# A change to a kernel

A Trainium2 kernel in raw Bass. Each change is traced through the code before it is run; then its result is given, and at the end why.

## The inputs

The reference program's inputs, by name, type and shape:

~~~text
x: float32 [2500, 256]
src: int32 [40000]
dst: int32 [40000]
edge_attr_256: float32 [40000, 256]
L0_gnn_W_l_f: float32 [128, 256]
L0_gnn_b_l_f: float32 [128]
L0_gnn_W_r_f: float32 [128, 256]
L0_gnn_W_l_b: float32 [128, 256]
L0_gnn_b_l_b: float32 [128]
L0_gnn_W_r_b: float32 [128, 256]
L0_gnn_gamma: float32 [256]
L0_gnn_beta: float32 [256]
L0_mix_wq: float32 [256, 256]
L0_mix_wk: float32 [256, 256]
L0_mix_wv: float32 [256, 256]
L0_mix_wo: float32 [256, 256]
L0_mix_bo: float32 [256]
L0_mix_ln_k_g: float32 [64]
L0_mix_ln_k_b: float32 [64]
L0_mix_ln_v_g: float32 [64]
L0_mix_ln_v_b: float32 [64]
L0_ffn_router_w: float32 [8, 256]
L0_ffn_w1: float32 [8, 256, 256]
L0_ffn_b1: float32 [8, 256]
L0_ffn_w2: float32 [8, 256, 256]
L0_ffn_b2: float32 [8, 256]
L1_gnn_W1: float32 [256, 256]
L1_gnn_b1: float32 [256]
L1_gnn_W2: float32 [256, 256]
L1_gnn_b2: float32 [256]
L1_mix_Wqkv: float32 [256, 768]
L1_mix_Wout: float32 [256, 256]
L1_mix_gamma: float32 [256]
L1_ffn_W1: float32 [256, 1024]
L1_ffn_b1: float32 [1024]
L1_ffn_Wg: float32 [1024, 8]
L1_ffn_bg: float32 [8]
L1_ffn_Wd: float32 [8, 1024, 256]
L1_ffn_bd: float32 [8, 256]
~~~

## The kernel

This version passes the check below. Parts that the changes do not touch are left out, as marked.

~~~python
import math
from contextlib import ExitStack, nullcontext
import concourse.bass as bass
from concourse import mybir
F32 = mybir.dt.float32
F16 = mybir.dt.float16
BF16 = mybir.dt.bfloat16
I32 = mybir.dt.int32
I16 = mybir.dt.int16
ALU = mybir.AluOpType
ACT = mybir.ActivationFunctionType
AX = mybir.AxisListType
NODES, DIM, EDGES = 2500, 256, 40000
P = 125
TILES = NODES // P
# ... lines 16 to 19 left out
BLOCKS, SET_BLOCKS, LANE_BLOCKS = -(-EDGES // 128), 8, 2
LANE, LANES_AT_ONCE = 32, 4
SETS = -(-BLOCKS // SET_BLOCKS)
LANES = SETS * LANES_AT_ONCE
TILE_SETS, LAST_SET = 4, 3
PART_RING = 8
PART_SLACK = PART_RING - LAST_SET - 2
ATTR_RING = 8
PAIRS, SET_PAIRS = -(-BLOCKS // 2), SET_BLOCKS // 2
EARLY = [10 + 20 * n for n in range(ATTR_RING)]
EARLY_SLOTS = 13
LATER = [k for k in range(PAIRS) if k not in EARLY]
ATTR_ORDER = EARLY + LATER
# ... lines 33 to 62 left out
class Program:
# ... lines 64 to 68 left out
    def ps(self, name, shape, dtype=F32, scope=None):
        return (scope or self.ctx).enter_context(self.nc.psum_tensor(name, shape, dtype))
# ... lines 71 to 104 left out
def layer_norm(p, c, name, x, xn, xn_T, measured_before=False):
    nc = p.nc
    with ExitStack() as scope:
# ... lines 108 to 111 left out
        turned = p.ps(f"{name}_turned", [128, 4, 512], scope=scope)
# ... lines 113 to 117 left out
        with nc.Block() as block:
# ... lines 119 to 150 left out
            def _(act):
                act.wait_ge(var_ready, 1)
                nc.scalar.activation(std[:], var[:], ACT.Sqrt).then_inc(std_ready, 1)
                for t in range(TILES):
                    act.wait_ge(transposed, t + 1)
                    nc.scalar.activation(xn_T[:, :, t * P:(t + 1) * P],
                                         turned[:, t % 4, 0:KB * P].rearrange("p (k n) -> p k n", k=KB),
                                         ACT.Copy).then_inc(copied, 1)
class EdgeKeys:
    GROUPS = WINDOWS // P
    def __init__(self, p, c, A, adj, wide, scope):
# ... lines 162 to 175 left out
        def spare(dtype, *shape):
            nonlocal taken
            size = math.prod(shape)
            part = late.bitcast(dtype)[:P, taken:taken + size]
            taken += size
            return part.rearrange("p (g n) -> p g n", g=shape[0]) if len(shape) > 1 else part
# ... lines 182 to 289 left out
def neighbour_sums(p, c, A, made_first, ek, adj, x, xn, xn_T, parts, sums, row_size, w_kv):
# ... lines 291 to 295 left out
    with ExitStack() as scope:
# ... lines 297 to 309 left out
        banks = p.ps("nm_banks", [128, 8, 512], scope=scope)
        acc, turned, total, projected = banks[:P, 0:2], banks[:P, 2:4].bitcast(F16), banks[:, 4:6], banks[:P, 6:8]
# ... lines 312 to 319 left out
        projected_ready, high_ready, low_ready = sem("projected_ready"), sem("high_ready"), sem("low_ready")
# ... lines 321 to 325 left out
        with nc.Block() as block:
# ... lines 327 to 349 left out
            def _(dve):
                def build(i):
# ... lines 352 to 354 left out
                    for hot, numbers, found in ((hot_a, order, ek.places), (hot_key, key_order, ek.keys)):
                        half_row = hot.shape[-1] // 2
                        every = [128, HOTS, half_row, 2]
                        last = nc.vector.tensor_tensor(hot[:, i % RING].rearrange("p n (m two) -> p n m two", two=2),
# ... lines 359 to 367 left out
                def keep_low(t):
                    dve.wait_ge(high_ready, t + 1)
                    split = projected[:, t % 2, 0:DIM].rearrange("p (d f) -> p d f", d=2)
                    nc.vector.tensor_tensor(parts[:, t, :, HALF + 1:], split, parts[:, t, :, 0:HALF], ALU.subtract).then_inc(low_ready, 1)
                def keep_total(n):
                    dve.wait_ge(total_ready, n + 1)
                    nc.vector.tensor_copy(sums[:, n % TILES, n // TILES, :], total[:P, n % 2, 0:HALF + 1]).then_inc(total_kept, 1)
# ... lines 375 to 468 left out
            def _(pe):
# ... lines 470 to 478 left out
                def sum_sources(t, j):
# ... lines 480 to 483 left out
                    for b in range(j * BATCHES, (j + 1) * BATCHES):
                        nc.tensor.matmul(total[:P, t % 2, 0:HALF + 1], adj_T[:, t % 2, b, :], parts[:, b, 0, 0:HALF + 1],
                                         start=(b == 0), stop=False, skip_group_check=True)
                        last = nc.tensor.matmul(total[:P, t % 2, 0:HALF], adj_T[:, t % 2, b, :], parts[:, b, 0, HALF + 1:],
# ... lines 488 to 497 left out
                def project(t):
# ... lines 499 to 501 left out
                    for k in range(KB):
                        last = nc.tensor.matmul(projected[:, t % 2, 0:DIM], xn_T[:, k, t * P:(t + 1) * P], w[:, k, :],
                                                start=(k == 0), stop=(k == KB - 1))
                    last.then_inc(projected_ready, 1)
# ... lines 506 to 514 left out
                for k in range(KB):
                    for d in range(2):
                        last = nc.tensor.transpose(total[:, 0, (k * 2 + d) * HALF:(k * 2 + d + 1) * HALF],
# ... lines 518 to 547 left out
                for b in range(TILES):
                    n = TILES + b
                    pe.wait_ge(total_kept, n - 1)
                    for t in range(TILES):
                        nc.tensor.matmul(total[:P, n % 2, 0:HALF + 1], adj[:P, t, b * P:(b + 1) * P], parts[:, t, 1, 0:HALF + 1],
                                         start=(t == 0), stop=False, skip_group_check=True)
                        last = nc.tensor.matmul(total[:P, n % 2, 0:HALF], adj[:P, t, b * P:(b + 1) * P], parts[:, t, 1, HALF + 1:],
# ... lines 555 to 557 left out
            def _(act):
                def keep_window(w_):
# ... lines 560 to 563 left out
                    nc.scalar.activation(adj_T[:, t % 2, :, j * STRIP:(j + 1) * STRIP].rearrange("p b (s d) -> p b s d", s=PER_STRIP),
                                         acc[:, w_ % 2, 0:PER_STRIP * KEYS].rearrange("p (s b d) -> p b s d", s=PER_STRIP, b=TILES),
                                         ACT.Copy).then_inc(window_kept, 1)
                def keep_turned(t, j):
                    i = t * BATCHES + j
                    act.wait_ge(turn_ready, i + 1)
                    nc.scalar.activation(adj[:P, t, j * BATCH * P:(j + 1) * BATCH * P].rearrange("p (b a) -> p b a", b=BATCH),
                                         turned[:, i % 2, 0:BATCH * 128].rearrange("p (b a) -> p b a", b=BATCH)[:, :, 0:P],
                                         ACT.Copy).then_inc(turn_kept[i % 2], 1)
# ... lines 573 to 575 left out
                def keep_rows(t):
                    act.wait_ge(transposed, t + 1)
                    nc.scalar.activation(xn_T[:, :, t * P:(t + 1) * P], norm_turned[:, t % 4, 0:KB * P].rearrange("p (k n) -> p k n", k=KB),
                                         ACT.Copy).then_inc(copied, 1)
                def keep_high(t):
                    act.wait_ge(projected_ready, t + 1)
                    nc.scalar.activation(parts[:, t, :, 0:HALF], projected[:, t % 2, 0:DIM].rearrange("p (d f) -> p d f", d=2),
                                         ACT.Copy).then_inc(high_ready, 1)
                act.wait_ge(made_first.made, 2)
                nc.scalar.activation(ident[:], c.ident[:P, :P], ACT.Copy)
                root(0, *NORMS[0])
                act.wait_ge(w_turned, 1)
                nc.scalar.activation(w[:].rearrange("p k n -> p (k n)"), total[:, 0, :], ACT.Copy).then_inc(w_kept, 1)
# ... lines 589 to 604 left out
def general_sums(p, c, A, flag, parts, sums):
    nc = p.nc
    SUB, GROUP, BATCH = 2, 2, 4
    BLOCKS, GROUPS, BATCHES = EDGE_TILES // SUB, TILES // GROUP, TILES // BATCH
    W = HALF + 1
    with ExitStack() as scope:
# ... lines 611 to 621 left out
        rows = p.ps("gs_rows", [P, CHUNKS, 512], scope=scope)
        turned = p.ps("gs_turned", [P, 2, 512], F32, scope)
        bank_in = p.ps("gs_bank_in", [P, 512], scope=scope)
# ... lines 625 to 630 left out
        with nc.Block() as block:
# ... lines 632 to 738 left out
            def _(act):
                def keep_rows(t, tt):
# ... lines 741 to 743 left out
                    nc.scalar.activation(adj[:, tt, :].rearrange("p (q n) -> p q n", q=CHUNKS), rows[:, :, 0:CHUNK],
                                         ACT.Copy).then_inc(rows_copied, 1)
                def keep_sum(t):
                    act.wait_ge(in_ready, t + 1)
                    nc.scalar.activation(row(sum_in, t), bank_in[:, 0:W], ACT.Copy).then_inc(in_copied, 1)
# ... lines 749 to 757 left out
class GraphRows:
    PIECES = 2 * CHUNKS
    EARLY = 3
# ... lines 761 to 771 left out
def linear_attention(p, c, A, x, xn_T, mixer, reloaded, lanes, w_kv, own, sums, row_size, in_degree, graph_rows):
# ... lines 773 to 776 left out
    BANKS = 4
    SIDE = DIM + 1
    with ExitStack() as scope:
# ... lines 780 to 796 left out
        banks = p.ps("la_projected", [128, BANKS, 512], scope=scope)
        projected, own_banks, turned = banks[:P], banks[:, 0:2], banks[:, 2:4]
        vk = p.ps("la_vk", [128, KB, 512], scope=scope)
        product = p.ps("la_product", [128, KB, 512], scope=scope)
        sem = lambda n: p.sem("la_" + n)
        loaded, projected_ready, kept, squared, summed = sem("loaded"), sem("projected_ready"), sem("kept"), sem("squared"), sem("summed")
# ... lines 803 to 808 left out
        rows, PIECES, EARLY = graph_rows, graph_rows.PIECES, graph_rows.EARLY
        own_bank = lambda n: product[:, 1, 0:CHUNK] if n < EARLY else own_banks[:, n % 2, 0:CHUNK]
# ... lines 811 to 816 left out
        with nc.Block() as block:
# ... lines 818 to 833 left out
            def _(pe):
                def project(t):
                    if t >= BANKS:
                        pe.wait_ge(kept, t - BANKS + 1)
                        pe.wait_ge(squared, t - BANKS + 1)
                    for k in range(KB):
                        last = nc.tensor.matmul(projected[:, t % BANKS, :], xn_T[:, k, t * P:(t + 1) * P], w_kv[:, k, :],
                                                start=(k == 0), stop=(k == KB - 1))
                    last.then_inc(projected_ready, 1)
# ... lines 843 to 852 left out
                def own_part(n):
# ... lines 854 to 856 left out
                    if n == EARLY:
                        pe.wait_ge(kept, TILES)
                        pe.wait_ge(squared, TILES)
                    if 1 <= n < EARLY:
                        pe.wait_ge(rows.own_kept, n)
                    elif n >= EARLY + 2:
# ... lines 863 to 890 left out
                own_part(EARLY)
# ... lines 892 to 894 left out
                pe.wait_ge(rows.own_kept, EARLY)
# ... lines 896 to 899 left out
                own_part(EARLY + 1)
# ... lines 901 to 906 left out
                for n in range(2, PIECES):
                    turn(n)
                    if n + EARLY < PIECES:
                        own_part(n + EARLY)
# ... lines 911 to 992 left out
            def _(act):
# ... lines 994 to 1001 left out
                for t in range(TILES):
                    act.wait_ge(projected_ready, t + 1)
                    if t >= 2:
                        act.wait_ge(summed, t - 1)
                    nc.scalar.activation(square[:, t % 2, :], projected[:, t % BANKS, :], ACT.Square).then_inc(squared, 1)
                    nc.scalar.activation(by_side(t), projected[:, t % BANKS, :].rearrange("p (n d) -> p n d", n=2), ACT.Copy).then_inc(kept, 1)
# ... lines 1008 to 1017 left out
                for b in range(KB):
                    for h in range(128 // HEAD0):
                        d = slice(h * HEAD0, (h + 1) * HEAD0)
                        last = nc.scalar.activation(heads_vk[d, b, d], heads_full[d, b, d], ACT.Copy, scale=1.0 / NODES)
                last.then_inc(heads_ready, 1)
                keep_own(EARLY)
                act.wait_ge(kv_wo_ready, 1)
                nc.scalar.activation(kv_wo[:], product[:, :, 0:DIM], ACT.Copy).then_inc(kv_wo_kept, 1)
                keep_own(EARLY + 1)
                act.wait_ge(mixer_ready, 1)
                nc.scalar.activation(mixer[:], product[:, :, 0:DIM], ACT.Copy)
                for n in range(EARLY + 2, PIECES):
# ... lines 1030 to 1041 left out
def sage_and_mix(p, c, x, xn_T, graph_rows, mixer, reloaded, lanes, weights):
    nc = p.nc
    done = p.retire()
    with ExitStack() as scope:
# ... lines 1046 to 1050 left out
        products = p.ps("sg_products", [128, 4, 512], scope=scope)
        mixed = lambda t: products[:P, t % 4, 0:DIM]
        back = p.ps("sg_back", [P, 2, 512], scope=scope)
# ... lines 1054 to 1058 left out
        PIECES = 2 * CHUNKS
# ... lines 1060 to 1136 left out
class EdgeLanes:
    def __init__(self, p, A, outer):
# ... lines 1139 to 1141 left out
        self.dst_f = p.sb("el_dst_f", [128, SETS * SET_BLOCKS], F32, outer)
        self.place = p.sb("el_place", [128, LANES, LANE_BLOCKS], F32, outer)
        self.row_node = p.sb("el_row_node", [128, SETS], F32, outer)
# ... lines 1145 to 1153 left out
    def enter(self, p, scope):
        sb = lambda name, shape, dtype=F32: p.sb("el_" + name, shape, dtype, scope)
        sem = lambda name: p.sem("el_" + name)
        self.dst = sb("dst", [128, SETS * SET_BLOCKS], I32)
# ... lines 1158 to 1161 left out
        self.set_low, self.set_high = sb("set_low", [TILES, SETS]), sb("set_high", [TILES, SETS])
        self.up_i, self.up, self.down = sb("up_i", [TILES, SETS], I32), sb("up", [TILES, SETS]), sb("down", [TILES, SETS])
# ... lines 1164 to 1188 left out
    def pool_steps(self, pool):
        nc = self.nc
        nc.gpsimd.iota(self.up_i[:], [[1, SETS]], base=1, channel_multiplier=0)
# ... lines 1192 to 1194 left out
    def vector_first(self, dve):
# ... lines 1196 to 1204 left out
        chain.tick(nc.vector.tensor_scalar(self.offset_i[:], self.offset_i[:], LANE - 1, None, ALU.bitwise_and))
# ... lines 1206 to 1208 left out
        nc.vector.tensor_scalar(self.down[:], self.up[:], -1.0, float(SETS + 1), ALU.mult, ALU.add)
        nc.vector.tensor_scalar(self.limit[:], self.limit[:], float(SETS - 1), float(1 - TILE_SETS), ALU.min, ALU.add)
        chain.tick(nc.vector.tensor_scalar(self.end[:], self.start[:], float(P - 1), None, ALU.add))
    def vector_steps(self, dve):
# ... lines 1213 to 1217 left out
        for lane in range(LANES_AT_ONCE):
            mine = slice(lane * LANE, (lane + 1) * LANE)
            nc.vector.tensor_scalar(self.row_node[mine, :].unsqueeze(2), self.lane_low[mine, :].rearrange("p (s l) -> p s l", l=LANES_AT_ONCE)[:, :, lane:lane + 1],
# ... lines 1221 to 1233 left out
        nc.vector.tensor_scalar(self.spread[:], self.spread[:], float(1 - LANE), None, ALU.add)
        chain.tick(nc.vector.tensor_scalar(self.first[:], self.first[:], -1.0, float(SETS), ALU.mult, ALU.add))
# ... lines 1236 to 1242 left out
        nc.vector.tensor_scalar(self.found[:, 2:3], self.found[:, 0:1], PART_RING - 1, None, ALU.bitwise_and)
# ... lines 1244 to 1254 left out
class Gate:
    def __init__(self, p, scope, name, top, bias=None):
# ... lines 1257 to 1260 left out
        self.peak, self.total, self.place = sb("peak", [P, TILES]), sb("total", [P, TILES]), sb("place", [P, TILES])
# ... lines 1262 to 1271 left out
    def vector_steps(self, dve, logits, ready, count):
# ... lines 1273 to 1288 left out
        then(nc.vector.tensor_reduce(self.total[:], self.prob[:], AX.X, ALU.add))
        then(nc.vector.reciprocal(self.total[:], self.total[:]))
        then(nc.vector.tensor_tensor(self.prob[:], self.prob[:], over(self.total), ALU.mult))
# ... lines 1292 to 1299 left out
class Dispatch:
    def __init__(self, p, c, scope, name, top, rows=P, before=None, number=None):
# ... lines 1302 to 1306 left out
        self.earlier = sb("earlier", [P, P])
# ... lines 1308 to 1319 left out
        self.before = p.ps(f"{name}_before", [P, top, W], scope=scope) if before is None else before
        self.number = p.ps(f"{name}_number", [P, top, W], scope=scope) if number is None else number
# ... lines 1322 to 1386 left out
class Origins:
    def __init__(self, p, scope, name, top, tiles, hot_row=None, values=None):
# ... lines 1389 to 1393 left out
        self.part_i, self.part = sb("part_i", [P, 1], I32), sb("part", [P, 1])
# ... lines 1395 to 1416 left out
    def vector_first(self, dve):
# ... lines 1418 to 1421 left out
        nc.vector.tensor_copy(self.part[:], self.part_i[:])
# ... lines 1423 to 1460 left out
    def scalar_steps(self, act):
        act.wait_ge(self.tiles_hot, 1)
        self.nc.scalar.activation(self.values[:, 0], self.hot_tile[:], ACT.Copy, scale=self.part[:]).then_inc(self.parted, 1)
# ... lines 1464 to 1471 left out
def mixture(p, c, A, state, x, xn, xn_T, first_w, first_b, edge):
# ... lines 1473 to 1478 left out
    with ExitStack() as scope:
# ... lines 1480 to 1482 left out
        banks = p.ps("mx_banks", [128, 8, 512], scope=scope)
# ... lines 1484 to 1495 left out
        router = sb("router", [128, KB, LANE])
# ... lines 1497 to 1518 left out
        turn_use = lambda r: len(EARLY) + r
        mean, var, half, std, shift = (sb(n, [P, TILES]) for n in ("mean", "var", "half", "std", "shift"))
        w2 = sb("w2", [128, EXPERTS * KB * DIM])
        w1 = sb("w1", [128, EXPERTS * KB * DIM])
        work, held = banks[:, 0:WORK], banks[:P, WORK:WORK + HELD]
        staged = lambda q: (w1[:P, q * 4 * DIM:(q + 1) * 4 * DIM] if q < 4 else w2[:P, EXPERTS * KB * DIM - 4 * DIM:]).rearrange("p (t d) -> p t d", d=DIM)
# ... lines 1525 to 1527 left out
        projected, rows_kept, last_kept = sem("projected"), sem("rows_kept"), sem("last_kept")
# ... lines 1529 to 1533 left out
        with nc.Block() as block:
            @block.sync
            def _(sp):
# ... lines 1537 to 1541 left out
                for e in range(EXPERTS):
                    mine = slice(e * KB * DIM, (e + 1) * KB * DIM)
                    sp.dma_start(w1[:, mine].rearrange("p (k n) -> p k n", k=KB), by_block(A["ffn0_w1"][e])).then_inc(w_loaded, 16)
# ... lines 1545 to 1551 left out
                for i in range(ATTR_RING):
                    load_attributes(sp, A, edge.attr, edge.attr_loaded, i)
# ... lines 1554 to 1563 left out
                for i in range(ATTR_RING, len(EARLY) + ATTR_RING):
                    sp.wait_ge(work_ready, i - ATTR_RING + 1)
                    load_attributes(sp, A, edge.attr, edge.attr_loaded, i)
# ... lines 1567 to 1593 left out
            def _(pe):
# ... lines 1595 to 1628 left out
                for first, last_chunk in ((0, 4), (4, CHUNKS)):
                    for k in range(KB):
                        for q in range(first, last_chunk):
                            lane = q % 4 * LANE
                            last = nc.tensor.matmul(banks[lane:lane + LANE, 4 + q % 4, 0:CHUNK] if q < 4 else banks[0:LANE, 3, 0:CHUNK],
# ... lines 1634 to 1661 left out
                def project_early(e):
                    if e >= WORK:
                        pe.wait_ge(work_kept, e - WORK + 1)
                    project_attributes(pe, nc, edge.attr, edge.attr_loaded, first_w, work[:, e % WORK, :], e).then_inc(work_ready, 1)
                def project_rows(r):
# ... lines 1667 to 1675 left out
                    last.then_inc(projected, 1)
# ... lines 1677 to 1682 left out
                for e in range(len(EARLY)):
# ... lines 1684 to 1690 left out
            def _(act):
                for q in range(CHUNKS):
                    act.wait_ge(routed, q + 1)
                    lane = q % 4 * LANE
                    nc.scalar.activation(logits_T[:, q * CHUNK:(q + 1) * CHUNK],
                                         banks[lane:lane + EXPERTS, 4 + q % 4, 0:CHUNK] if q < 4 else banks[0:EXPERTS, 3, 0:CHUNK],
                                         ACT.Copy).then_inc(logits_kept, 1)
# ... lines 1698 to 1702 left out
                for s in range(-W_KEPT + 1, STEPS):
                    ahead = s + W_KEPT - 1
                    if ahead < STEPS:
                        if ahead >= W_KEPT:
                            act.wait_ge(up_ready, ahead - W_KEPT + 1)
                        for i in tiles_of(ahead):
                            at = i % (2 * W_KEPT)
                            experts[at] = owner(act, i)
                            nc.scalar.activation(w1_now[:, at, :], w1[:, bass.ds(experts[at] * (KB * DIM), KB * DIM)], ACT.Copy).then_inc(w1_kept, 1)
# ... lines 1712 to 1721 left out
                def keep_early(e):
                    act.wait_ge(work_ready, e + 1)
                    nc.scalar.activation(edge.early[:, e, :], work[:, e % WORK, :], ACT.Copy).then_inc(work_kept, 1)
                def keep_turned(r):
                    act.wait_ge(work_ready, turn_use(r) + 1)
                    nc.scalar.activation(xn_T[:, :, 2 * r * P:(2 * r + 2) * P],
                                         work[:, turn_use(r) % WORK, 0:KB * 2 * P].rearrange("p (k n) -> p k n", k=KB), ACT.Copy).then_inc(work_kept, 1)
                def begin_bias(r):
                    nc.scalar.activation(held[:, r % HELD, :].rearrange("p (t d) -> p t d", d=DIM),
                                         first_b[:].unsqueeze(1).broadcast_to([P, 2, DIM]), ACT.Copy).then_inc(biased, 1)
                def keep_rows(r):
                    act.wait_ge(projected, r + 1)
                    nc.scalar.activation(staged(r // 2)[:, r % 2 * 2:r % 2 * 2 + 2, :], held[:, r % HELD, :].rearrange("p (t d) -> p t d", d=DIM),
                                         ACT.Copy).then_inc(rows_kept, 1)
# ... lines 1736 to 1738 left out
                for e in range(len(EARLY)):
# ... lines 1740 to 1756 left out
            def _(dve):
# ... lines 1758 to 1766 left out
                then(nc.vector.tensor_tensor(gate.total[:], gate.best[0][:], gate.best[1][:], ALU.add))
                then(nc.vector.tensor_scalar(gate.total[:], gate.total[:], 1e-12, None, ALU.max))
                then(nc.vector.reciprocal(gate.total[:], gate.total[:]))
                for n in range(TOP):
                    then(nc.vector.tensor_tensor(gate.best[n][:], gate.best[n][:], gate.total[:], ALU.mult))
# ... lines 1772 to 1827 left out
                for r in pairs_in(CHUNKS - 1):
                    dve.wait_ge(projected, r + 1)
# ... lines 1830 to 1832 left out
def load_attributes(sp, A, attr, attr_loaded, i):
    k = ATTR_ORDER[i]
    s, j = k // SET_PAIRS, k % SET_PAIRS
    source = A["edge_attr_sets"][s][:, j * 2 * DIM:(j + 1) * 2 * DIM] if s < SETS - 1 else A["edge_attr_tail"]
    sp.dma_start(attr[:, i % ATTR_RING, 0:2 * DIM if s < SETS - 1 else DIM], source).then_inc(attr_loaded[i % ATTR_RING], 16)
def project_attributes(pe, nc, attr, attr_loaded, w, into, i):
    pe.wait_ge(attr_loaded[i % ATTR_RING], (i // ATTR_RING + 1) * 16)
    k = ATTR_ORDER[i]
    for n in range(min(2, BLOCKS - 2 * k)):
        for f in range(KB):
            last = nc.tensor.matmul(into[:, n * DIM:(n + 1) * DIM], attr[:, i % ATTR_RING, (n * KB + f) * 128:(n * KB + f + 1) * 128],
                                    w[:, f, :], start=(f == 0), stop=(f == KB - 1))
    return last
class Attention:
# ... lines 1847 to 1850 left out
    def __init__(self, p, c, x, xn, xn_T, in_degree, w, scope):
# ... lines 1852 to 1863 left out
        self.bank = p.ps("at_bank", [128, 3, 512], scope=scope)
# ... lines 1865 to 1875 left out
    def tensor(self, pe, u):
        nc, bank, xn_T, w = self.nc, self.bank, self.xn_T, self.w
# ... lines 1878 to 1918 left out
        if 0 <= n < TILES and not second:
# ... lines 1920 to 1922 left out
            for part in range(2):
                for b in range(KB):
                    last = nc.tensor.matmul(bank[:P, 0, part * DIM:(part + 1) * DIM], xn_T[:, b, tile_of(n)],
                                            w.qkv[:, b, 2 * part * DIM:(2 * part + 1) * DIM], start=(b == 0), stop=(b == KB - 1))
# ... lines 1927 to 1953 left out
        nc, x, xn, bank, w, chain = self.nc, self.x, self.xn, self.bank, self.w, self.chain
# ... lines 1955 to 2011 left out
            s6, half, mean, var = self.stats[:].rearrange("p (t k) -> p k t", k=6), self.half, self.mean, self.var
            dve.wait_ge(self.measured, TILES)
            nc.vector.tensor_tensor(half[:], s6[:, 1, :], s6[:, 4, :], ALU.subtract)
            nc.vector.tensor_tensor(mean[:], s6[:, 1, :], s6[:, 4, :], ALU.add)
            chain.tick(nc.vector.tensor_tensor(var[:], s6[:, 2, :], s6[:, 5, :], ALU.add))
            chain.wait(dve)
            nc.vector.tensor_scalar(mean[:], mean[:], 0.5, None, ALU.mult)
            chain.tick(nc.vector.scalar_tensor_tensor(half[:], half[:], 0.25, half[:], ALU.mult, ALU.mult))
            chain.wait(dve)
            chain.tick(nc.vector.scalar_tensor_tensor(var[:], var[:], 1.0 / DIM, half[:], ALU.mult, ALU.add))
            chain.wait(dve)
            nc.vector.tensor_scalar(var[:], var[:], LN_EPS, None, ALU.add).then_inc(self.var_ready, 1)
        if u == self.JOIN and h == 0:
            dve.wait_ge(self.std_ready, 1)
            inverse_root(dve, nc, chain, self.std, self.var, self.half)
        if self.JOIN <= u < self.JOIN + TILES // 2:
            tiles = (2 * (u - self.JOIN), 2 * (u - self.JOIN) + 1)
            for t in tiles:
                if h == 0:
                    chain.wait(dve)
                    nc.vector.scalar_tensor_tensor(xn[:, t, 0:DIM], xn[:, t, 0:DIM], self.mean[:, t:t + 1], w.gamma[:],
                                                   ALU.subtract, ALU.mult).then_inc(self.gained, 1)
                else:
                    dve.wait_ge(self.gained, t + 1)
                    dve.wait_ge(self.based, 2 * TILES)
                    nc.vector.scalar_tensor_tensor(x[:, t, :], xn[:, t, 0:DIM], self.std[:, t:t + 1], x[:, t, :], ALU.mult, ALU.add)
    def scalar(self, act, u, h):
        nc, xn, bank = self.nc, self.xn, self.bank
        if 1 <= u <= self.KEYS and h == 0:
            for t in (2 * u - 2, 2 * u - 1):
                act.wait_ge(self.k_ready, t // 2 + 1)
                act.wait_ge(self.based, t + 1)
                nc.scalar.activation(xn[:, t, 0:DIM], bank[:P, t % 3, 0:DIM], ACT.Copy).then_inc(self.k_kept, 1)
        t, late = divmod(u - self.PAIRS_AT - 1, 2)
        if 1 <= t <= TILES and not late and h == 0:
            act.wait_ge(self.stepped, t + 1)
            nc.scalar.activation(self.xn_T[:, :, (t - 1) * P:t * P], bank[:, 1, 0:KB * P].rearrange("p (k n) -> p k n", k=KB),
                                 ACT.Copy).then_inc(self.q_kept, 1)
        if 0 <= t < TILES:
            if not late and h == 1:
                act.wait_ge(self.q_less, t + 1)
                if t == 0:
                    act.wait_ge(self.prepared, 1)
                if t >= 2:
                    act.wait_ge(self.stepped, t)
                nc.scalar.activation(self.v[:, t % 2, :, 0:128], bank[:P, 0, DIM:2 * DIM].rearrange("p (b d) -> p b d", b=KB),
                                     ACT.Copy).then_inc(self.v_kept, 1)
                nc.scalar.activation(self.q[:], self.q[:], ACT.Exp).then_inc(self.q_exped, 1)
            if late and h == 0:
                act.wait_ge(self.k_less, t + 1)
                nc.scalar.activation(xn[:, t, 0:DIM], xn[:, t, 0:DIM], ACT.Exp).then_inc(self.k_exped, 1)
        if u == self.SCALE + 1 and h == 0:
            act.wait_ge(self.kv_turned, 1)
            for b in range(KB):
                for i in range(128 // HEAD1):
                    d = slice(i * HEAD1, (i + 1) * HEAD1)
                    last = nc.scalar.activation(self.heads_vk[d, b, d], bank[d, 1, b * 128 + i * HEAD1:b * 128 + (i + 1) * HEAD1], ACT.Copy)
            last.then_inc(self.heads_ready, 1)
        if self.OUTS < u <= self.OUTS + TILES // 2 and h == 0:
            for t in (2 * (u - self.OUTS) - 2, 2 * (u - self.OUTS) - 1):
                act.wait_ge(self.out_ready, t // 2 + 1)
                act.wait_ge(self.stepped, TILES + 1)
                nc.scalar.activation(xn[:, t, 0:DIM], bank[:P, t % 3, 0:DIM], ACT.Copy).then_inc(self.out_kept, 1)
        if u == self.NORM and h == 1:
            act.wait_ge(self.var_ready, 1)
# ... lines 2077 to 2088 stand in the diff
        gathered = sb("gathered", [128, GATHERED, DIM])
        hidden = sb("hidden", [128, HIDDEN_RING * SET_BLOCKS, DIM])
        order_i, order = sb("order_i", [128, P], I32), sb("order", [128, P])
        hot = sb("hot", [128, 2, SET_BLOCKS, LANE])
# ... lines 2093 to 2100 stand in the diff
        hot_ready, lane_summed, lane_kept = sem("hot_ready"), sem("lane_summed"), sem("lane_kept")
        tile_hot_ready, tile_summed, tile_kept = sem("tile_hot_ready"), sem("tile_summed"), sem("tile_kept")
        slots = lambda s: slice((s % HIDDEN_RING) * SET_BLOCKS, (s % HIDDEN_RING) * SET_BLOCKS + SET_BLOCKS)
        def pair_slots(k):
            at, n = slots(k // SET_PAIRS).start + 2 * (k % SET_PAIRS), len(blocks_of(k))
            return hidden[:, at:at + n, :]
        with nc.Block() as block:
            @block.sync
# ... lines 2109 to 2115 stand in the diff
                nc.gpsimd.iota(order_i[:], [[1, P]], base=0, channel_multiplier=0).then_inc(numbered, 1)
                pool.wait_ge(edge.stored, 32 * CHUNKS)
                for n in range(BLOCKS):
                    if n >= GATHERED:
                        pool.wait_ge(pre_ready, (n - GATHERED) // 2 + 1)
                    nc.gpsimd.indirect_dma_start(
                        out=gathered[:, n % GATHERED, :], out_offset=None, in_=edge.table, in_offset=bass.IndirectOffsetOnAxis(
                            ap=lanes.which[:, n:n + 1].bitcast(mybir.dt.uint32), axis=0)).then_inc(got[n % GATHERED], 16)
            @block.tensor
            def _(pe):
                def project(k):
# ... lines 2127 to 2157 stand in the diff
                for s in range(SETS):
                    for k in pairs_of(s):
                        if k in LATER:
# ... lines 2161 to 2175 stand in the diff
                    for t in tiles_after(s):
                        first = dve.value_load(lanes.firsts[0:1, t, 0:1], min_val=0, max_val=SETS - TILE_SETS)
                        if t >= 2:
                            dve.wait_ge(tile_summed, t - 1)
                        for k in range(TILE_SETS):
                            last = nc.vector.tensor_scalar(tile_hot[:, t % 2, k, :], order[:], float(t * P),
                                                           lanes.row_node[:, bass.ds(first + k, 1)], ALU.add, ALU.is_equal)
                        last.then_inc(tile_hot_ready, 1)
                dve.wait_ge(numbered, 1)
                dve.wait_ge(edge.stored, 32 * CHUNKS)
                nc.vector.tensor_copy(order[:], order_i[:]).then_inc(ordered, 1)
                dve.wait_ge(ordered, 1)
                attention.vector_first(dve)
                for s in range(SETS):
                    if s >= 2:
                        dve.wait_ge(lane_summed, s - 1)
                    at = slice(s * LANES_AT_ONCE, (s + 1) * LANES_AT_ONCE)
                    nc.vector.tensor_tensor(hot[:, s % 2], order[:, 0:LANE].unsqueeze(1).broadcast_to([128, SET_BLOCKS, LANE]),
                                            lanes.place[:, at, :].rearrange("p l b -> p (l b)").unsqueeze(2)
                                            .broadcast_to([128, SET_BLOCKS, LANE]), ALU.is_equal).then_inc(hot_ready, 1)
                    for k in pairs_of(s):
                        if s >= HIDDEN_RING and k == pairs_of(s)[0]:
                            dve.wait_ge(lane_summed, s - HIDDEN_RING + 1)
                        if k in EARLY:
# ... lines 2200 to 2206 stand in the diff
                        width, at = len(blocks_of(k)), 2 * k % GATHERED
                        nc.vector.tensor_tensor(pair_slots(k), ahead[:, 0:width, :], gathered[:, at:at + width, :],
                                                ALU.add).then_inc(pre_ready, 1)
                        if s < SETS - 1:
                            attention.vector(dve, k // 2, k % 2)
                    if s >= 1:
                        tile_hots(s - 1)
                tile_hots(SETS - 1)
            @block.scalar
            def _(act):
# ... lines 2217 to 2240 stand in the diff
def general_messages(p, c, A, lanes, w1, table, hidden_sum):
    nc = p.nc
    with ExitStack() as scope:
        sb = lambda name, shape, dtype=F32: p.sb("gm_" + name, shape, dtype, scope)
        sem = lambda n: p.sem("gm_" + n)
        order = sb("order", [128, NODES], I16)
        attr = sb("attr", [128, SET_BLOCKS * DIM])
        which = sb("which", [128, 1], I32)
        gathered, hidden = sb("gathered", [128, DIM]), sb("hidden", [128, DIM])
        hot = sb("hot", [128, TILES, P])
        projected = p.ps("gm_projected", [128, 512], scope=scope)
        total = p.ps("gm_total", [P, 4, 512], scope=scope)
        made, loaded, copied, passed, got = sem("made"), sem("loaded"), sem("copied"), sem("passed"), sem("got")
        projected_ready, pre_ready, hidden_ready = sem("projected_ready"), sem("pre_ready"), sem("hidden_ready")
        hot_ready, summed, added = sem("hot_ready"), sem("summed"), sem("added")
        flat = lambda a: a.rearrange("p a d -> p (a d)")
        with nc.Block() as block:
            @block.sync
            def _(sp):
                with only_if(sp, lanes.wide):
                    sp.sem_inc(pre_ready, 1)
                    with sp.Fori(0, SETS - 1) as s:
                        sp.wait_ge(pre_ready, s * SET_BLOCKS + 1)
                        sp.dma_start(attr[:], A["edge_attr_sets"][bass.ds(s, 1)].rearrange("a p x -> p (a x)")).then_inc(loaded, 16)
                    sp.wait_ge(pre_ready, (SETS - 1) * SET_BLOCKS + 1)
                    sp.dma_start(attr[:, 0:DIM], A["edge_attr_tail"]).then_inc(loaded, 16)
                    sp.wait_ge(loaded, SETS * 16)
            @block.gpsimd
            def _(pool):
                def gather(n, now):
                    pool.wait_ge(pre_ready, n + 1)
                    nc.gpsimd.tensor_copy(which[:], now).then_inc(copied, 1)
                    pool.wait_ge(copied, n + 1)
                    pool.sem_inc(passed, 1)
                    nc.gpsimd.indirect_dma_start(out=gathered[:], out_offset=None, in_=table, in_offset=bass.IndirectOffsetOnAxis(
                        ap=which[:].bitcast(mybir.dt.uint32), axis=0)).then_inc(got, 16)
                with only_if(pool, lanes.wide):
                    nc.gpsimd.iota(order[:], [[1, NODES]], base=0, channel_multiplier=0)
                    nc.gpsimd.memset(hidden_sum[:], 0.0).then_inc(made, 1)
                    with pool.Fori(0, BLOCKS) as n:
                        gather(n, lanes.which[:, bass.ds(n, 1)])
                    pool.wait_ge(got, BLOCKS * 16)
            @block.tensor
            def _(pe):
                def message(n, j):
                    pe.wait_ge(pre_ready, n + 1)
                    for f in range(KB):
                        last = nc.tensor.matmul(projected[:, 0:DIM], attr[:, (j * KB + f) * 128:(j * KB + f + 1) * 128], w1[:, f, :],
                                                start=(f == 0), stop=(f == KB - 1))
                    last.then_inc(projected_ready, 1)
                    pe.wait_ge(hidden_ready, n + 1)
                    for t in range(TILES):
                        pe.wait_ge(hot_ready, n * TILES + t + 1)
                        pe.wait_ge(added, n * TILES + t + 1)
                        nc.tensor.matmul(total[:, t % 4, 0:DIM], hot[:, t, :], hidden[:], start=True, stop=True).then_inc(summed, 1)
                with only_if(pe, lanes.wide):
                    with pe.Fori(0, SETS - 1) as s:
                        pe.wait_ge(loaded, s * 16 + 16)
                        for j in range(SET_BLOCKS):
                            message(s * SET_BLOCKS + j, j)
                    pe.wait_ge(loaded, SETS * 16)
                    message(BLOCKS - 1, 0)
            @block.vector
            def _(dve):
                with only_if(dve, lanes.wide):
                    dve.wait_ge(made, 1)
                    dve.sem_inc(added, 4)
                    with dve.Fori(0, BLOCKS) as n:
                        dve.wait_ge(projected_ready, n + 1)
                        dve.wait_ge(got, n * 16 + 16)
                        dve.wait_ge(summed, n * TILES + 1)
                        nc.vector.tensor_tensor(hidden[:], projected[:, 0:DIM], gathered[:], ALU.add).then_inc(pre_ready, 1)
                        for t in range(TILES):
                            nc.vector.tensor_scalar(hot[:, t, :], order[:, t * P:(t + 1) * P], lanes.dst_f[:, bass.ds(n, 1)], None,
                                                    ALU.is_equal).then_inc(hot_ready, 1)
                        for t in range(TILES):
                            dve.wait_ge(summed, n * TILES + t + 2)
                            dve.wait_ge(added, n * TILES + t + 4)
                            nc.vector.tensor_tensor(hidden_sum[:, t, :], total[:, t % 4, 0:DIM], hidden_sum[:, t, :],
# ... lines 2320 to 2327 left out
def node_messages(p, c, x, hidden_sum, w):
    nc = p.nc
    done = p.retire()
    with ExitStack() as scope:
        sum_T = p.sb("ms_sum_T", [128, 2, KB * P], scope=scope)
        outs = p.ps("ms_outs", [P, 4, 512], scope=scope)
        turned = p.ps("ms_turned", [128, 2, 512], scope=scope)
        sum_turned, sum_copied, message_ready, added = (p.sem("ms_sum_turned"), p.sem("ms_sum_copied"), p.sem("ms_message_ready"),
                                                        p.sem("ms_added"))
        with nc.Block() as block:
# ... lines 2338 to 2341 left out
            def _(pe):
                def turn(t):
                    if t >= 2:
                        pe.wait_ge(sum_copied, t - 1)
                    for b in range(KB):
                        last = nc.tensor.transpose(turned[:, t % 2, b * P:(b + 1) * P],
                                                   hidden_sum[:, t, b * 128:(b + 1) * 128], c.ident[:P, :P])
# ... lines 2349 to 2362 left out
            def _(act):
                for t in range(TILES):
# ... lines 2365 to 2367 left out
                    nc.scalar.activation(sum_T[:, t % 2, :], turned[:, t % 2, 0:KB * P], ACT.Copy).then_inc(sum_copied, 1)
# ... lines 2369 to 2395 left out
class EdgeInputs:
    def __init__(self, p, A, scope):
        self.table = p.nc.dram_tensor("edge_table", [NODES, DIM], F32).ap()
        self.attr = p.sb("em_attr", [128, ATTR_RING, 2 * DIM], scope=scope)
        self.early = p.sb("em_early", [128, EARLY_SLOTS, 2 * DIM], scope=scope)
        self.attr_loaded = [p.sem(f"em_attr_loaded{u}", False) for u in range(ATTR_RING)]
        self.stored, self.weights = p.sem("em_stored", False), EdgeWeights(p, A, scope)
def layer1(p, c, A, x, xn, xn_T, lanes, in_degree, w1, edge):
    done = p.retire()
    w = edge.weights
    with ExitStack() as scope:
        hidden_sum = p.sb("hidden_sum", [P, TILES, DIM], scope=scope)
        with ExitStack() as edges:
            attention = Attention(p, c, x, xn, xn_T, in_degree, w, edges)
            edge_messages(p, c, A, lanes, w1, edge, hidden_sum, attention, done)
            p.reuse(done)
        general_messages(p, c, A, lanes, w1, edge.table, hidden_sum)
        node_messages(p, c, x, hidden_sum, w)
def norm_and_one_expert(p, c, A, state, x, xn, xn_T_flat, out):
# ... lines 2415 to 2419 left out
    with ExitStack() as scope:
# ... lines 2421 to 2423 left out
        banks = p.ps("oe_banks", [128, 8, 512], scope=scope)
# ... lines 2425 to 2433 left out
        w1 = sb("w1", [128, KB, HIDDEN])
        wg = sb("wg", [128, HB, LANE])
# ... lines 2436 to 2466 left out
        with nc.Block() as block:
            @block.sync
            def _(sp):
                sp.dma_start(w1[:], by_block(A["ffn1_W1"])).then_inc(w1_loaded, 16)
# ... lines 2471 to 2488 left out
            def _(pool):
                nc.gpsimd.memset(fold[:], 0.0).then_inc(folded, 1)
                for lane in range(LANES_AT_ONCE):
                    pool.wait_ge(folded, lane + 1)
                    nc.gpsimd.affine_select(out=fold[:], in_=fold[:], compare_op=ALU.not_equal, fill=1.0, base=-lane * LANE,
# ... lines 2494 to 2518 left out
            def _(pe):
# ... lines 2520 to 2526 left out
                def raise_up(q):
                    pe.wait_ge(norm_kept, 4 * (q + 1))
                    for m in range(HB):
# ... lines 2530 to 2532 left out
                        for k in range(KB):
                            last = nc.tensor.matmul(up[:, i % 2, 0:CHUNK], w1[:, k, m * 128:(m + 1) * 128],
# ... lines 2535 to 2539 left out
                def gate_lanes(q):
# ... lines 2541 to 2543 left out
                    for m in range(HB):
                        lane = m % LANES_AT_ONCE * LANE
                        last = nc.tensor.matmul(gated_bank[lane:lane + LANE, 0:CHUNK], wg[:, m, :], hidden[:, q % 2, m, :],
# ... lines 2547 to 2613 left out
            def _(act):
                def keep_norm(t):
                    act.wait_ge(norm_turned, t + 1)
                    nc.scalar.activation(xn_T[:, :, t * P:(t + 1) * P], turned[:, t % 4, 0:KB * P].rearrange("p (k n) -> p k n", k=KB),
                                         ACT.Copy).then_inc(norm_kept, 1)
# ... lines 2619 to 2630 left out
                def keep_logits(q):
# ... lines 2632 to 2634 left out
                    nc.scalar.activation(logits_T[:, q % 2, :], gated_bank[:, 0:CHUNK], ACT.Copy).then_inc(logits_kept, 1)
                def keep_hidden(t):
                    act.wait_ge(tabled[t % STAGES], t // STAGES * 32)
                    for half in range(2):
                        n = 2 * t + half
                        act.wait_ge(turn_ready, n + 1)
                        nc.scalar.activation(stage(t)[:, 2 * half:2 * half + 2, :],
                                             turned[:P, n % 4, :].rearrange("p (m d) -> p m d", m=2), ACT.Copy).then_inc(kept_by_act, 1)
# ... lines 2643 to 2657 left out
                for i in range(TILED):
# ... lines 2659 to 2661 left out
                    nc.scalar.activation(rows_T[:, i % 4, 0:512], turned[:, i % 2 * 2, :], ACT.Copy).then_inc(low_kept, 1)
# ... lines 2663 to 2769 left out
def laid_out(i):
# ... lines 2771 to 2774 left out
    attr = np.concatenate([keep(i["edge_attr_256"]), np.zeros((BLOCKS * 128 - EDGES, DIM), np.float32)])
    blocks = attr.reshape(BLOCKS, 128, KB, 128).transpose(0, 3, 2, 1).reshape(BLOCKS, 128, DIM)
    a = {
# ... lines 2778 to 2787 left out
        "edge_attr_sets": np.ascontiguousarray(blocks[:-1].reshape(SETS - 1, SET_BLOCKS, 128, DIM).transpose(0, 2, 1, 3))
        .reshape(SETS - 1, 128, -1),
# ... lines 2790 to 2818 left out
~~~

## The check

Each version is built for the chip and then run in the instruction-level simulator with its race detector on. The run must end, and the outputs must be finite and agree with the reference within bounds. A version can fail by a data race, a semaphore race, a deadlock, NaN or inf, wrong values, a read of memory that it has not written, or a refusal by the build. The simulator fills memory that was never written with NaN and refuses most reads of bytes that still belong to an earlier tile. The race detector takes semaphore waits and drains, with what follows from them, as order. Queue order serves between TensorE's matmuls and transposes, except in the row-tile case below; on another engine it does not order a compute instruction's write after an earlier compute instruction's read, whatever the distance. It also counts as data races, when nothing orders them, two engines on one PSUM bank and 32-partition quadrant, reads included; two matmuls from different row tiles of one tiling mode into one bank and quadrant; and two Pool instructions in which different Q7 cores both read or both write the same 16 partitions, the cores being counted from each operand's start partition. A wait on an engine's compute instruction covers its earlier compute instructions. Most reads of SBUF or PSUM bytes last written under another tensor's name are refused, padding included.

## Change 1, to the kernel above

~~~diff
--- before.py
+++ after.py
@@ -2077,12 +2077,13 @@
             nc.scalar.activation(self.std[:], self.var[:], ACT.Sqrt).then_inc(self.std_ready, 1)
 def edge_messages(p, c, A, lanes, w1, edge, hidden_sum, attention, done):
     nc = p.nc
-    GATHERED, HIDDEN_RING, BANKS = 12, 2, 3
+    GATHERED, HIDDEN_RING, BANKS = 12, 2, 4
     attr, attr_loaded = edge.attr, edge.attr_loaded
     pairs_of = lambda s: range(s * SET_PAIRS, min((s + 1) * SET_PAIRS, PAIRS))
     blocks_of = lambda k: range(2 * k, min(2 * k + 2, BLOCKS))
     last_set = lambda t: min(SETS - 1, 2 * t + LAST_SET)
     tiles_after = lambda s: [t for t in range(TILES) if last_set(t) == s]
+    tiles_until = lambda s: len([t for t in range(TILES) if last_set(t) <= s])
     with ExitStack() as scope:
         sb = lambda name, shape, dtype=F32: p.sb("em_" + name, shape, dtype, scope)
         sem = lambda n, recycled=True: p.sem("em_" + n, recycled)
@@ -2093,8 +2094,8 @@
         tile_hot = sb("tile_hot", [128, 2, TILE_SETS, P])
         part = sb("part", [128, PART_RING + TILE_SETS - 1, DIM])
         projected = p.ps("em_projected", [128, BANKS, 2, DIM], scope=scope)
-        lane_sum = p.ps("em_lane_sum", [128, 512], scope=scope)
-        total = p.ps("em_total", [P, 512], scope=scope)
+        set_sums = p.ps("em_set_sums", [128, 2, DIM], scope=scope)
+        lane_sum, total = set_sums[:, 0], set_sums[:P, 1]
         got = [sem(f"got{u}", False) for u in range(GATHERED)]
         numbered, ordered = sem("numbered"), sem("ordered")
         projected_ready, pre_ready, hidden_ready = sem("projected_ready"), sem("pre_ready"), sem("hidden_ready")
@@ -2109,7 +2110,7 @@
             def _(sp):
                 clear(sp, done)
                 for i in range(len(EARLY) + ATTR_RING, PAIRS):
-                    sp.wait_ge(projected_ready, i - len(EARLY) - ATTR_RING + 1)
+                    sp.wait_ge(projected_ready, LATER[i - len(EARLY) - ATTR_RING] // 2 + 1)
                     load_attributes(sp, A, attr, attr_loaded, i)
             @block.gpsimd
             def _(pool):
@@ -2127,31 +2128,34 @@
                     r = LATER.index(k)
                     if r >= BANKS:
                         pe.wait_ge(pre_ready, LATER[r - BANKS] + 1)
-                    project_attributes(pe, nc, attr, attr_loaded, w1, projected[:, r % BANKS].rearrange("p n d -> p (n d)"),
-                                       len(EARLY) + r).then_inc(projected_ready, 1)
+                    last = project_attributes(pe, nc, attr, attr_loaded, w1, projected[:, r % BANKS].rearrange("p n d -> p (n d)"), len(EARLY) + r)
+                    if k % 2 or k + 1 not in LATER:
+                        last.then_inc(projected_ready, 1)
                 def sum_lanes(s):
                     pe.wait_ge(hot_ready, s + 1)
                     pe.wait_ge(hidden_ready, pairs_of(s)[-1] + 1)
                     if s >= 1:
                         pe.wait_ge(lane_kept, s)
+                    if tiles_until(s - 1):
+                        pe.wait_ge(tile_kept, tiles_until(s - 1))
                     for b in range(LANE_BLOCKS):
                         for lane in range(LANES_AT_ONCE):
                             n = lane * LANE_BLOCKS + b
                             if s * SET_BLOCKS + n < BLOCKS:
                                 alone = s * SET_BLOCKS + n + 1 == BLOCKS
-                                last = nc.tensor.matmul(lane_sum[lane * LANE:(lane + 1) * LANE, 0:DIM], hot[:, s % 2, n, :],
+                                last = nc.tensor.matmul(lane_sum[lane * LANE:(lane + 1) * LANE, :], hot[:, s % 2, n, :],
                                                         hidden[:, slots(s).start + n, :], start=(b == 0),
                                                         stop=(b == LANE_BLOCKS - 1 or alone))
                     last.then_inc(lane_summed, 1)
-                def sum_tiles(s):
+                def sum_tiles(s, lanes_summed):
                     for t in tiles_after(s):
                         first = pe.value_load(lanes.firsts[0:1, t, 2:3], min_val=0, max_val=PART_RING - 1)
-                        pe.wait_ge(lane_kept, s + 1)
+                        pe.wait_ge(lane_kept, lanes_summed)
                         pe.wait_ge(tile_hot_ready, t + 1)
                         if t >= 1:
                             pe.wait_ge(tile_kept, t)
                         for k in range(TILE_SETS):
-                            last = nc.tensor.matmul(total[:, 0:DIM], tile_hot[:, t % 2, k, :],
+                            last = nc.tensor.matmul(total, tile_hot[:, t % 2, k, :],
                                                     part[:, bass.ds(first + k, 1), :].rearrange("p a d -> p (a d)"),
                                                     start=(k == 0), stop=(k == TILE_SETS - 1))
                         last.then_inc(tile_summed, 1)
@@ -2161,15 +2165,15 @@
                             project(k)
                         if k % SET_PAIRS == 1:
                             attention.tensor(pe, 2 * s)
+                        if s >= 2 and k == pairs_of(s)[:2][-1]:
+                            sum_tiles(s - 2, s - 1)
                     if s >= 1:
                         sum_lanes(s - 1)
-                    if s >= 2:
-                        sum_tiles(s - 2)
                     if s < SETS - 1:
                         attention.tensor(pe, 2 * s + 1)
                 sum_lanes(SETS - 1)
-                sum_tiles(SETS - 2)
-                sum_tiles(SETS - 1)
+                for s in (SETS - 2, SETS - 1):
+                    sum_tiles(s, SETS)
             @block.vector
             def _(dve):
                 def tile_hots(s):
@@ -2200,7 +2204,7 @@
                             ahead = edge.early[:, EARLY.index(k), :].rearrange("p (n d) -> p n d", d=DIM)
                         else:
                             r = LATER.index(k)
-                            dve.wait_ge(projected_ready, r + 1)
+                            dve.wait_ge(projected_ready, k // 2 + 1)
                             ahead = projected[:, r % BANKS]
                         for n in blocks_of(k):
                             dve.wait_ge(got[n % GATHERED], 16 * (n // GATHERED + 1))
@@ -2217,24 +2221,24 @@
                 def keep_lanes(s):
                     act.wait_ge(lane_summed, s + 1)
                     if s % PART_RING < TILE_SETS - 1:
-                        nc.scalar.activation(part[:, PART_RING + s % PART_RING, :], lane_sum[:, 0:DIM], ACT.Copy)
-                    nc.scalar.activation(part[:, s % PART_RING, :], lane_sum[:, 0:DIM], ACT.Copy).then_inc(lane_kept, 1)
+                        nc.scalar.activation(part[:, PART_RING + s % PART_RING, :], lane_sum, ACT.Copy)
+                    nc.scalar.activation(part[:, s % PART_RING, :], lane_sum, ACT.Copy).then_inc(lane_kept, 1)
                 def keep_tiles(s):
                     for t in tiles_after(s):
                         act.wait_ge(tile_summed, t + 1)
-                        nc.scalar.activation(hidden_sum[:, t, :], total[:, 0:DIM], ACT.Copy).then_inc(tile_kept, 1)
+                        nc.scalar.activation(hidden_sum[:, t, :], total, ACT.Copy).then_inc(tile_kept, 1)
                 for s in range(SETS):
                     for k in pairs_of(s):
                         act.wait_ge(pre_ready, k + 1)
                         nc.scalar.activation(pair_slots(k), pair_slots(k), ACT.Relu).then_inc(hidden_ready, 1)
                         if s < SETS - 1:
                             attention.scalar(act, k // 2, k % 2)
+                        if s >= 2 and k == pairs_of(s)[:3][-1]:
+                            keep_tiles(s - 2)
                         if s >= 1 and k == pairs_of(s)[0] + 3:
                             keep_lanes(s - 1)
                     if s == SETS - 1:
                         keep_lanes(s - 1)
-                    if s >= 2:
-                        keep_tiles(s - 2)
                 keep_lanes(SETS - 1)
                 keep_tiles(SETS - 2)
                 keep_tiles(SETS - 1)
~~~

### Trace

1. The hunks, in order.
- `BANKS` 3 to 4 (ring of `projected`); new `tiles_until(s)`.
- `em_lane_sum` and `em_total`, one bank each, become halves of one bank `em_set_sums` [128, 2, 256].
- The sync engine's wait on `projected_ready` is renumbered.
- `project` increments `projected_ready` only on odd `k`, or when `k + 1` is not in `LATER`.
- `sum_lanes` gains a `tile_kept` wait; `sum_tiles` takes its `lane_kept` value as an argument.
- `sum_tiles(s - 2)` moves to after the second pair of set `s`; the tail becomes a loop with `SETS`.
- The vector wait becomes `k // 2 + 1`.
- On the scalar engine, `keep_tiles(s - 2)` moves to after the third pair, ahead of `keep_lanes(s - 1)`.

2. Sizes. BLOCKS = 313, SETS = 40, PAIRS = 157. Set 39 holds only pair 156. EARLY is 10, 30, ..., 150, all even, so LATER has 149 entries. `last_set(t)` gives 3, 5, ..., 37 for t = 0..17 and 39 for t = 18 and 19.

3. PSUM space. `at_bank` 3 + `projected` 4 × 2 KiB + `set_sums` 2 × 256 × 4 B = one bank, total 8. The earlier form was 3 + 3 + 1 + 1 = 8. `projected[:, r % 4]` is exactly one bank, so no matmul output crosses a bank. `lane_sum` is [128, 256] and `total` is [125, 256]; the outputs and scalar-engine copies match these shapes.

4. Does the `projected_ready` numbering hold? For half j = k // 2 the pairs are 2j and 2j + 1. If both are in LATER, only the odd one increments. If 2j is EARLY (10: j = 5), pair 11 increments. Pair 156 has no pair 157, so it increments. An even k never has an EARLY successor. So each j from 0 to 78 gives one increment, and after half j the count is j + 1. The vector wait for pair 11 is 6, for pair 156 is 79; both are met exactly by their halves.

5. Does an even pair waiting for its odd partner make a cycle? `project(k + 1)` waits for `pre_ready` of `LATER[r + 1 - 4]`, an earlier pair than k. Between an even and an odd pair the tensor queue holds nothing else: attention and `sum_tiles` follow index 1, `sum_lanes` follows index 3. The ring of 4 lets both members of a half be outstanding. This closes.

6. Attribute slots. Load i = 16 reuses the slot of i = 8, which is LATER[0] = 0, and waits for 1. That count arrives after pair 1, whose completion covers pair 0. Pair 1 uses i = 9, already issued by the mixture. In general load i needs at most the projection of LATER[i - 15], whose attribute index is i - 7, issued earlier. Last i = 156: LATER[140], in range. No overwrite before use and no stall.

7. The shared bank. Could the tensor engine write one half while the scalar engine reads the other? The Trainium skill's PSUM page counts that as a collision on bank × quadrant even for disjoint columns. Before `sum_tiles(s - 2, s - 1)` in set s, the lane sums issued are 0..s-2, or s - 1 of them, and `pe.wait_ge(lane_kept, lanes_summed)` waits for s - 1. All lane reads are therefore finished. Each further tile waits for `tile_kept >= t`.

The opposite direction: `sum_lanes(s - 1)` follows in set s and waits for `tiles_until(s - 2)`, exactly all tiles issued so far, plus `lane_kept >= s - 1`. First case: set 5 sums tile 0 after `lane_kept` 4, then `sum_lanes(4)` waits for `tile_kept` 1. Middle, set 21: `sum_tiles(19)` sums tile 8 after `lane_kept` 20, then `sum_lanes(20)` waits for 9. Both directions close. In `keep_lanes` the first copy carries no increment, but the second one's increment covers it.

8. Written bits. The skill says a first matmul clears bits over the whole bank on its quadrants, but not data. Does a `total` start spoil an open lane group? Lane groups for b = 0 and 1 end with `stop` inside one `sum_lanes` call, and a tile's four matmuls are consecutive, so no group is open across the two. The four lanes open in four different quadrants. All contractions use 128 rows, so no two row tiles meet.

Set 39 writes only lane 0 while `keep_lanes(39)` reads all 128 partitions. Lanes 1 to 3 keep set 38's sums in columns 0..255 under the same tensor name: `total` writes only columns 256..511. Clearing does not remove them, and their handling by the tile masks is as in set 39's earlier form. The bytes are written and finite.

9. Now order between queues. Scalar engine in set s: relu pairs 0, 1, 2, attention for u = 2s + 1 at h = 0, `keep_tiles(s - 2)`, relu pair 3, `keep_lanes(s - 1)`. Tensor engine: pairs 0 and 1, `attention.tensor(2s)`, `sum_tiles(s - 2)`, pairs 2 and 3, `sum_lanes(s - 1)`, `attention.tensor(2s + 1)`.
- `sum_tiles(s - 2)` needs `keep_lanes(s - 2)`, in scalar set s - 1, and `tile_hots(s - 2)`, at the end of vector set s - 1. Neither needs tensor work of set s.
- `keep_tiles(s - 2)` needs relu of pair 2, so pairs 2 and 3 projected, which come after `sum_tiles(s - 2)` but before `sum_lanes(s - 1)`. Consistent.
- `sum_lanes(s - 1)` needs that `keep_tiles`, then `keep_lanes(s - 1)` follows. Consistent.

10. New dependency: `sum_lanes(s - 1)` now waits for scalar attention u = 2s + 1, h = 0, and `tensor(2s + 1)` stands behind it. Does that scalar step need `tensor(2s + 1)`? The printed waits lag: `1 <= u <= self.KEYS` waits for `k_ready` u, `u == self.SCALE + 1` waits for `kv_turned`, `self.OUTS < u` waits for `out_ready` u - OUTS, and the pair steps use `u - self.PAIRS_AT - 1`. The first three point to `tensor(u - 1)`, here `tensor(2s)`, which is issued earlier; the pair step at this odd u waits for `k_less`. The producers' lines are left out, so this closes on the offsets alone and remains the residual doubt.

11. Ring `part`. `keep_lanes(s - 1)` overwrites set s - 9's slot. It now follows `keep_tiles(s - 2)`, so every tile sum through last set s - 2 has finished reading. This order is stronger than before. The `lane_kept` value s - 1 means sets 0..s - 2 are present, equal to the former `s + 1` for that argument.

12. The end. Set 39 on the tensor engine: project 156, `sum_tiles(37, 38)` since `[:2][-1]` is 156, with `lane_kept` 38 from scalar set 38. `sum_lanes(38)` waits for `tile_kept` 18; scalar set 39 runs `keep_tiles(37)` after relu 156, then `keep_lanes(38)`. `sum_lanes(39)` waits for 39 and 18. The tail has no tiles for set 38; tiles 18 and 19 wait for `lane_kept` 40 and `tile_kept` 18, 19. `tile_kept` 18 comes from `keep_tiles(37)`; `keep_lanes(39)` and `keep_tiles(39)` supply `lane_kept` 40 and `tile_kept` 19 in that order. `tile_hots(39)` needs `tile_summed` 17 and 18, already possible.

13. Weighing. No fault follows from the printed lines. The riskiest access is the scalar read of one half of `em_set_sums` against tensor writes to the other; `pe.wait_ge(tile_kept, tiles_until(s - 1))` and `pe.wait_ge(lane_kept, lanes_summed)` close it. A hang through the unseen attention producers is the remaining possibility. The forecast is a pass.

Verdict before the run: it passes the check (chance of passing: 88 in 100).

### Result

The version passed the check. It also gave the right result on a Trainium2 chip.

## Why change 1 passed

A near version failed with a data race:

~~~text
PsumBankConflict: PSUM bank conflict (core 0): Activation READ(em_set_sums) and the earlier PE WRITE(em_set_sums) both use PSUM bank 7, partitions 0-31, and nothing orders them: the earlier instruction is PE instruction #3614 and engine Activation is only synchronized with PE instructions through #3609.
Prior Instruction I-13424 :  PE Matmult out=[dt.float32@em_set_sums_set:[[512, 32], [1, 256]]] in=[dt.float32@em_hidden_set+256:[[4096, 128], [1, 256]], dt.float32@em_hot_set+32:[[512, 128], [1, 32]]] start_tensor_calc=False stop_tensor_calc=True tile_size=(128, 32) tile_position=(0, 0) 
[cut]
~~~

From that version to this one:

~~~diff
--- before.py
+++ after.py
@@ -2137,6 +2137,6 @@
                     if s >= 1:
                         pe.wait_ge(lane_kept, s)
-                    if tiles_until(s - 2):
-                        pe.wait_ge(tile_kept, tiles_until(s - 2))
+                    if tiles_until(s - 1):
+                        pe.wait_ge(tile_kept, tiles_until(s - 1))
                     for b in range(LANE_BLOCKS):
                         for lane in range(LANES_AT_ONCE):
~~~

The easiest break is the shared bank: `lane_sum, total = set_sums[:, 0], set_sums[:P, 1]` puts both sums in one PSUM bank. In the kernel before, `em_lane_sum` and `em_total` were separate tensors, each a full bank. The rule, from the check and the skill's PSUM page, is that two engines must be kept apart per bank and 32-partition quadrant, even at disjoint columns.

In set 5 the tensor engine sums tile 0, then calls `sum_lanes(4)`. With `tiles_until(s - 1)` it waits for `tile_kept` 1, so `keep_tiles(3)` has finished reading `total`. The reverse order comes from `pe.wait_ge(lane_kept, lanes_summed)`.

The near version asked for `tiles_until(s - 2)`, which at s = 4 is 0, so no wait. Its message shows exactly that hole: the PE write has hidden offset 256 and hot offset 32, that is block n = 1, lane 0, b = 1 of an even set, and the read is by Activation on `em_set_sums`. Tiles end after odd sets up to 37, so the short wait lags precisely at the even lane sums from 4 to 38. The reader is likely `keep_tiles`; the message does not name its columns. The scalar engine was ordered only through #3609, before write #3614.

The trace in hindsight. The forecast was right, and step 7 decided it by checking both directions of the shared bank with correct counts. One statement in step 9 is false: "`keep_tiles(s - 2)` needs relu of pair 2, so pairs 2 and 3 projected". EARLY pairs 10, 30, ..., 150 are all 4s + 2, so in the eight sets 2, 7, ..., 37 pair 2 is taken from `edge.early` and needs no projection; no cycle follows. Step 10 rested on attention lines left out, and step 8's mask remark on left-out code; the pass in the simulator and the right result on the chip show no hang or wrong values there.

To carry over. When two PSUM tensors are merged into one bank, check that each engine's write waits for the other engine's last read of either half, and count that wait against everything already issued, not one step short.
